# A change to a kernel

A Trainium2 kernel in raw Bass. Each change is traced through the code before it is run; then its result is given, and at the end why.

## The inputs

The reference program's inputs, by name, type and shape:

~~~text
x: float32 [3125, 256]
src: int32 [50000]
dst: int32 [50000]
edge_attr_64: float32 [50000, 64]
L0_gnn_W1: float32 [64, 256]
L0_gnn_b1: float32 [256]
L0_gnn_W2: float32 [256, 256]
L0_gnn_b2: float32 [256]
L0_gnn_U1: float32 [512, 256]
L0_gnn_c1: float32 [256]
L0_gnn_U2: float32 [256, 256]
L0_gnn_c2: float32 [256]
L0_mix_wq: float32 [256, 256]
L0_mix_wk: float32 [256, 256]
L0_mix_wv: float32 [256, 256]
L0_mix_wo: float32 [256, 256]
L0_mix_bo: float32 [256]
L0_mix_ln_k_g: float32 [64]
L0_mix_ln_k_b: float32 [64]
L0_mix_ln_v_g: float32 [64]
L0_mix_ln_v_b: float32 [64]
L0_ffn_gate_w: float32 [256, 16]
L0_ffn_gate_b: float32 [16]
L0_ffn_w1: float32 [16, 256, 512]
L0_ffn_w2: float32 [16, 256, 512]
L0_ffn_w3: float32 [16, 512, 256]
~~~

## The kernel

This version passes the check below. Parts that the changes do not touch are left out, as marked.

~~~python
import concourse.bass as bass
import concourse.mybir as mybir
from contextlib import ExitStack
f32 = mybir.dt.float32
f32r = mybir.dt.float32r
i32 = mybir.dt.int32
ALU = mybir.AluOpType
ACT = mybir.ActivationFunctionType
X = mybir.AxisListType.X
P = 128
N, D, E, RB = 3125, 256, 50000, 64
DC = D // P
NT = -(-N // P)
NP = NT * P
LAST = N - (NT - 1) * P
EG = 512
ET = EG // P
# ... lines 18 to 21 left out
NW = -(-NP // FW)
AW = NW * FW
FAR = 1 << 20
HEADS, HD = 4, 64
NX, HF = 16, 512
HC = HF // P
SB = 256
CH = 6
LAG = 8
TC = 5
HALF = 12
KLAG = 8
CAPB = (2 * N - NX) // SB + NX
# ... lines 35 to 41 stand in the diff
def nothing():
    pass
def ds(start, size):
    return bass.ds(start, size)
def in_pairs(eng, n, body, peeled=False):
    if peeled:
        body(0, 0, 0)
        body(1, 0, 1)
    with eng.Fori(int(peeled), n // 2) as j:
        body(j * 2, j, 0)
        body(j * 2 + 1, j, 1)
    if n % 2:
        body(n - 1, n // 2, 0)
def last_pair(eng, lastp):
    return eng.value_load(lastp[0:1, 0:1], min_val=LOWP - 1, max_val=CAPB // 2 - 2) + 1
def gps_layer(nc, x_d, src_d, dst_d, first_d, rbf_d, W1_d, b1_d, W2_d, b2_d, U1_d, c1_d, U2_d, c2_d,
# ... lines 58 to 64 stand in the diff
            return ctx.enter_context(nc.sbuf_tensor(name, shape, dt))
        def sem(name):
            return ctx.enter_context(nc.semaphore(name))
        ident = sb("ident", [P, P])
# ... lines 69 to 75 stand in the diff
        b1 = sb("b1", [P, DC])
        W2 = sb("W2", [P, DC, D])
        b2bc = sb("b2bc", [P, 2, D])
        U1 = sb("U1", [P, 2 * DC, D])
        c1 = sb("c1", [P, DC])
# ... lines 81 to 90 left out
        xnT = sb("xnT", [P, DC, NP])
        xn = [sb(f"xn{i}", [P, D]) for i in range(2)]
# ... lines 93 to 103 left out
        big = sb("big", [P, NT * 2 * D])
        def part(mem, at, *shape):
            size = 1
            for n in shape:
                size *= n
            ap = mem[:, at:at + size]
            if len(shape) == 3:
                return ap.rearrange("p (a b c) -> p a b c", a=shape[0], b=shape[1])
            return ap if len(shape) == 1 else ap.rearrange("p (a b) -> p a b", a=shape[0])
        kvc = part(big, 0, NT, 2 * D)
        agg = part(big, 0, DC, AW)
        EV = DC * AW
        th = [part(big, EV + ET * D * i, ET, D) for i in range(2)]
        hg = [part(big, EV + ET * D * (2 + i), ET, D) for i in range(2)]
        msg = [part(big, EV + ET * D * (4 + i), ET, D) for i in range(2)]
# ... lines 119 to 124 left out
        xTs = [[part(fr, 6144 + 512 * (2 * i + k), DC, SB) for k in range(2)] for i in range(2)]
        hids = [[part(fr, 8192 + HC * SB * (2 * i + k), HC, SB) for k in range(2)] for i in range(2)]
# ... lines 127 to 138 left out
        idx = [sb(f"idx{i}", [P, ET], i32) for i in range(2)]
# ... lines 140 to 145 left out
        MX = EV + ET * D * 5
        kvt = part(big, MX, DC, P)
        kv_t = part(big, MX + 256, P)
        kv_r = part(big, MX + 384, P)
        A1 = part(big, MX + 512, DC, D)
        kv_s = v_b[:, 0:1]
        sst = [part(hflat, 256 * i, DC, P) for i in range(2)]
        TX = NT * NX
        lg = part(big, EV, NT, NX)
        ohx = [part(big, EV + TX * (1 + k), NT, NX) for k in range(2)]
        m12 = part(big, EV + TX * 3, NT, NX)
        t_a = part(big, EV + TX * 4, NT, NX)
        t_b = part(big, EV + TX * 5, NT, NX)
        t_et = part(big, EV + TX * 6, NX, NT)
        t_in = part(big, EV + TX * 7, NX, NT)
        t_ex = part(big, EV + TX * 8, NX, NT)
        top = part(big, EV + TX * 9, 2, NT)
        n_e = part(big, EV + TX * 9 + 64, NX)
        c_e = part(big, EV + TX * 9 + 80, NX)
        cend = part(big, EV + TX * 9 + 96, NX)
        off = part(big, EV + TX * 9 + 112, NX)
        c_i = sb("c_i", [P, NX], i32)
        texp_f = part(big, EV + TX * 9 + 128, CAPB)
        tcmp = part(big, EV + TX * 10, CAPB, NX)
        onerow = part(big, EV + TX * 10 + CAPB * NX, TX)
        texp = sb("texp", [P, CAPB], i32)
        lastp = sb("lastp", [P, 1], i32)
        posf = part(big, EV + TX * 6 + 0, 2, NT)
        posi = sb("posi", [P, 2, NT], i32)
        bits = part(big, EV + TX * 6 + 64, 2, NT).bitcast(i32)
        lof = part(big, EV + TX * 6 + 128, 2, NT)
        hif = part(big, EV + TX * 6 + 192, 2, NT)
        wts = sb("wts", [P, 2, NT])
# ... lines 179 to 194 stand in the diff
        s_cen = sem("wkv_centred")
        s_x = [sem(f"x_in{i}") for i in range(4)]
        s_edge = sem("edge_tables_in")
        s_src = sem("src_in")
        s_const = sem("constants_made")
# ... lines 200 to 242 left out
        s_x1 = sem("x1_made")
        s_xn2 = sem("xn2_made")
        s_xn2st = [sem(f"xn2_stored{i}") for i in range(2)]
        s_tp2 = sem("xn2_transposed")
        s_xt2 = sem("xt2_copied")
        s_lg = sem("logits_done")
        s_m12 = sem("choices_made")
# ... lines 250 to 256 stand in the diff
        s_win = [[sem(f"w_in{r}{i}") for i in range(2)] for r in range(3)]
        s_wh = [sem(f"w_high{r}") for r in range(3)]
        s_wlo = [sem(f"w_low{r}") for r in range(3)]
        s_sidx = sem("slot_indices_staged")
# ... lines 261 to 265 left out
        s_hdl = sem("expert_hidden_low")
        s_didx = sem("slot_rows_staged")
        s_h = sem("expert_up_done")
        s_g = sem("expert_silu_done")
# ... lines 270 to 278 stand in the diff
        @block.sync
        def _(sp):
            for k, (a, b) in enumerate(((0, HALF // 2), (HALF // 2, HALF), (HALF, NT - 1))):
                sp.dma_start(x[:, a:b, :], x_d[a * P:b * P, :].rearrange("(t p) d -> p t d", p=P)).then_inc(s_x[k], 16)
            sp.wait_ge(s_xpad, 1)
            sp.dma_start(x[0:LAST, NT - 1, :], x_d[(NT - 1) * P:N, :]).then_inc(s_x[3], 16)
            sp.dma_start(dsti, dst_d).then_inc(s_edge, 16)
            sp.dma_start(basei[:, :], first_d.to_broadcast([P, NG])).then_inc(s_edge, 16)
            sp.dma_start(srcs[:, :], src_d).then_inc(s_src, 16)
            def store_xn(t, j, p):
                sp.wait_ge(s_xn, t + 1)
                sp.dma_start(xn_d[ds(t * P, P), :], xn[p][:, :]).then_inc(s_xnst[p], 16)
            in_pairs(sp, NT, store_xn)
            def edges(n0, h0):
                def load(i, j, p):
                    sp.wait_ge(s_rlo, n0 + i + 1)
                    for half in range(2):
                        sp.dma_start(rbf[p][half * RB:(half + 1) * RB, :],
                                     rbf_d[ds(i, 1), :, :].rearrange("a r e -> (a r) e")).then_inc(s_rbf[p], 16)
                in_pairs(sp, NG, load)
            sp.wait_ge(s_flag, 1)
            edges(0, 0)
            left = sp.value_load(flag[0:1, 0:1], min_val=0, max_val=E)
# ... lines 302 to 311 stand in the diff
                for r in range(3):
                    if not first:
                        sp.wait_ge(s_wlo[r], i - 1)
                    if r < 2:
                        for m, w_d in enumerate((w1_d, w2_d)):
                            sp.dma_start(wst[r][p][:, 2 * m:2 * m + 2, :],
                                         w_d[ds(e, 1), :, r * SB:(r + 1) * SB].rearrange("e (c p) h -> p (e c) h", p=P))\
                                .then_inc(s_win[r][p], 16)
                    else:
                        sp.dma_start(wst[r][p], w3_d[ds(e, 1), :, :].rearrange("e (c p) h -> p (e c) h", p=P))\
# ... lines 322 to 324 left out
            end = last_pair(sp, lastp)
            with sp.Fori(1, CAPB // 2) as j:
                with sp.If(end > j - 1):
                    load_w(j * 2, 0)
# ... lines 329 to 340 stand in the diff
            def link(ins):
                steps[0] += 1
                ins.then_inc(s_pc, 1)
                pool.wait_ge(s_pc, steps[0])
            pool.memset(x[:, NT - 1, :], 0.0).then_inc(s_xpad, 1)
            link(pool.memset(ident[:, :], 0.0))
            link(pool.affine_select(out=ident[:, :], in_=ident[:, :], compare_op=ALU.not_equal, fill=1.0,
                                    base=0, pattern=[[-1, P]], channel_multiplier=1))
            link(pool.memset(ones[:, :], 1.0))
            link(pool.affine_select(out=before[:, :], in_=ones[:, :], compare_op=ALU.is_gt, fill=0.0,
# ... lines 351 to 357 stand in the diff
            link(pool.affine_select(out=valid[:, :], in_=ones[:, 0:1], compare_op=ALU.is_gt, fill=0.0,
# ... lines 359 to 365 stand in the diff
            pool.wait_ge(s_par, 16 * NPAR)
            link(pool.tensor_tensor(cb[:, 0, :], cb[:, 0, :], cb[:, 1, :], ALU.add))
            def keep(t, p):
                pool.wait_ge(s_xt, t + 1)
                pool.tensor_copy(xnT[:, :, ds(t * P, P)], xt[p][:, :, :]).then_inc(s_xnT, 1)
                pool.wait_ge(s_xn, t + 1)
                pool.tensor_tensor(x[:, ds(t, 1), :], x[:, ds(t, 1), :], cb[:, 0:1, :], ALU.add).then_inc(s_xcb, 1)
            def scale_v(t, p):
                pool.wait_ge(s_kvr, t + 1)
                pool.wait_ge(s_khp, t + 1)
                pool.tensor_tensor(vhs[p].rearrange("p (h d) -> p h d", d=HD),
                                   kvc[:, ds(t, 1), D:2 * D].rearrange("p a (h d) -> p (a h) d", d=HD),
                                   kvr[:, ds(t * 8 + 4, 4)].unsqueeze(2).to_broadcast([P, 4, HD]), ALU.mult)\
                    .then_inc(s_vh, 1)
            with pool.Fori(0, KLAG // 2) as j:
                keep(j * 2, 0)
                keep(j * 2 + 1, 1)
            with pool.Fori(KLAG // 2, NT // 2) as j:
# ... lines 384 to 388 left out
            with pool.Fori((NT - 1 - KLAG) // 2, NT // 2) as j:
# ... lines 390 to 395 left out
            def edges(n0, h0):
                def gather(i, j, p):
                    pool.wait_ge(s_msg, n0 + i + 1)
                    pool.tensor_copy(idx[p][:, :], srcs[:, ds(i * ET, ET)]).then_inc(s_idx, 1)
                    pool.wait_ge(s_src, 16)
                    pool.wait_ge(s_idx, n0 + i + 1)
                    for s in range(ET):
                        pool.indirect_dma_start(hg[p][:, s, :], None, xn_d[:, :],
                                                bass.IndirectOffsetOnAxis(idx[p][:, s:s + 1], 0))\
                            .then_inc(s_hg[p], 16)
                in_pairs(pool, NG, gather)
# ... lines 407 to 411 left out
            with pool.If(left > 0):
                with pool.Fori(0, NW) as w:
                    edges((w + 1) * NG, (w + 1) * (NG // 2))
            def stage(t, j, p):
# ... lines 416 to 421 stand in the diff
            def gather_slots(i, p):
                pool.wait_ge(s_xsp, i + 1)
                pool.tensor_copy(idx[p][:, 0:2], tab[:, ds(i * 2, 2)]).then_inc(s_sidx, 1)
                pool.wait_ge(s_tabi, 1)
                pool.wait_ge(s_sidx, i + 1)
                for s in range(2):
# ... lines 428 to 454 stand in the diff
                return ap.rearrange("(a n) -> a n", a=1).to_broadcast([parts, n])
            act.dma_start(wkv[:, :, :], wkvT_d.rearrange("(c p) n -> p c n", p=P)).then_inc(s_wkv, 16)
            for dst, src in (
                (W1[0:RB, :], W1_d), (W1[RB:P, :], W1_d), (W2[:, :, :], W2_d.rearrange("(c p) n -> p c n", p=P)),
                (b1[:, :], b1_d),
                (c1[:, :], c1_d),
                (b2bc[:, 0, :], row(b2_d, D)), (b2bc[:, 1, :], row(b2_d, D)),
# ... lines 462 to 465 left out
                (cb[:, 0, :], row(c2_d, D)), (cb[:, 1, :], row(bo_d, D)),
                (kgb[:, 0, 0:HD], row(kg_d, HD)), (kgb[:, 0, HD:P], row(kg_d, HD)),
                (kgb[:, 1, 0:HD], row(kb_d, HD)), (kgb[:, 1, HD:P], row(kb_d, HD)),
# ... lines 469 to 472 left out
                (gw[:, :, :], gw_d.rearrange("(c p) n -> p c n", p=P)), (gb[:, :], row(gb_d, NX)),
# ... lines 474 to 476 left out
            def copy_xt(t, p):
# ... lines 478 to 480 left out
                act.copy(xt[p][:, :, :], ps[:, p, 0:D].rearrange("p (c q) -> p c q", c=DC)).then_inc(s_xt, 1)
            def drain_kv(t, j, p):
                act.wait_ge(s_kv, t + 3)
                act.copy(kvc[:, ds(t, 1), :].rearrange("p a c -> p (a c)"), ps[:, 2 + p, :])
# ... lines 485 to 487 left out
            with act.Fori(0, NT // 2) as j:
# ... lines 489 to 494 left out
            for dst, src in ((W1s[0], W1[:, :]), (W2s[0], W2[:, :, :])):
                act.copy(dst, src).then_inc(s_whi, 1)
            act.sem_inc(s_silu, 4)
            act.wait_ge(s_sq, NT + 2)
            def edges(n0, h0):
                def rbf_high(i, j, p):
                    act.wait_ge(s_rbf[p], (h0 + j + 1) * 32)
                    act.wait_ge(s_w1, (n0 + i) * 2 + 2)
                    act.copy(rbs[p], rbf[p][:, :]).then_inc(s_rhi, 1)
                def silu(i, p):
# ... lines 505 to 510 left out
                    act.copy(h1s[p][0], h1f[:, :, :]).then_inc(s_hhi, 1)
                def tanh(i, p):
                    act.wait_ge(s_zb, (n0 + i) * 2 + 4)
                    act.activation(th[p], th[p], ACT.Tanh, scale=0.5).then_inc(s_th, 1)
# ... lines 515 to 519 left out
                with act.Fori(0, NG // 2 - 2) as j:
# ... lines 521 to 536 left out
            with act.If(left > 0):
                with act.Fori(0, NW) as w:
                    edges((w + 1) * NG, (w + 1) * (NG // 2))
            act.sem_inc(s_us, 2)
            def u1_silu(t, j, p):
                act.wait_ge(s_u1, t + 1)
                act.wait_ge(s_uo, t + 1)
                for m in range(DC):
                    last = act.activation(sst[p][:, m, :], ps[:, p, m * P:(m + 1) * P], ACT.Silu, bias=c1[:, m:m + 1])
                last.then_inc(s_us, 1)
            def copy_xt2(t, p):
                act.wait_ge(s_tp2, t + 3)
                act.wait_ge(s_lg, t + 1)
                act.copy(xt2[p], ps[:, 4 + p, 0:D].rearrange("p (c q) -> p c q", c=DC)).then_inc(s_xt2, 1)
            with act.Fori(0, LAG // 2) as j:
# ... lines 552 to 554 left out
            with act.Fori(LAG // 2, NT // 2) as j:
# ... lines 556 to 559 left out
            with act.Fori((NT - 1 - LAG) // 2, NT // 2) as j:
# ... lines 561 to 565 left out
            act.sem_inc(s_y, 2)
            def w_high(r, i, j, p, first=False):
# ... lines 568 to 570 left out
                act.copy(ws[r][0], wst[r][p]).then_inc(s_wh[r], 1)
            def slots_high(i, p):
                act.wait_ge(s_xsp, i + 3)
                act.wait_ge(s_h, i * 4 + 4)
                act.copy(xTs[p][0], ps[:, 7, :].rearrange("p (c q) -> p c q", c=DC)).then_inc(s_xhi, 1)
# ... lines 576 to 579 left out
            def hid_high(i, p, q):
                act.wait_ge(s_hid, i * 2 + q + 3)
                act.wait_ge(s_o, i + 1)
                act.copy(hids[p][0][:, 2 * q:2 * q + 2, :], hidf[q]).then_inc(s_hdh, 1)
            def copy_y(i, j, p):
# ... lines 585 to 591 stand in the diff
                    w_high(0, i + 1, jn, 1 - p)
                    slots_high(i + 1, 1 - p)
                hid_high(i, p, 0)
                w_high(2, i, j, p, first=(type(i) is int and i == 0))
                if not (type(i) is int and i == 0):
# ... lines 597 to 599 left out
                if not last:
# ... lines 601 to 609 left out
            end = last_pair(act, lastp)
            with act.Fori(2, CAPB // 2 - 1) as j:
                with act.If(end > j):
                    block_steps(j * 2, j, 0, j)
                    block_steps(j * 2 + 1, j, 1, j + 1)
# ... lines 615 to 626 stand in the diff
            def link(ins):
                steps[0] = steps[0] + 1
                ins.then_inc(s_dve, 1)
                dve.wait_ge(s_dve, steps[0])
            def rsqrt(y, v, a, b):
                link(dve.tensor_scalar(a.bitcast(i32), v.bitcast(i32), 1, None, ALU.arith_shift_right))
                link(dve.tensor_scalar(y.bitcast(i32), a.bitcast(i32), -1.0, MAGIC, ALU.mult, ALU.add))
                for _ in range(3):
                    link(dve.tensor_tensor(a, y, y, ALU.mult))
                    link(dve.scalar_tensor_tensor(b, a, -0.5, v, ALU.mult, ALU.mult))
                    link(dve.scalar_tensor_tensor(y, b, 1.5, y, ALU.add, ALU.mult))
            def layer_stats(t, n):
                a, b, v = v_a[:, 0:n], v_b[:, 0:n], v_c[:, 0:n]
                q = slice(t, t + n)
                link(dve.tensor_tensor(a, st6[:, q, 1], st6[:, q, 4], ALU.add))
                link(dve.tensor_scalar(mean[:, q], a, 0.5, None, ALU.mult))
                link(dve.tensor_tensor(a, st6[:, q, 1], st6[:, q, 4], ALU.subtract))
                link(dve.tensor_tensor(b, a, a, ALU.mult))
                link(dve.tensor_tensor(a, st6[:, q, 2], st6[:, q, 5], ALU.add))
                link(dve.tensor_scalar(b, b, 0.25, EPS, ALU.mult, ALU.add))
                link(dve.scalar_tensor_tensor(v, a, 1.0 / D, b, ALU.mult, ALU.add))
# ... lines 648 to 650 left out
            for k in range(2):
                dve.wait_ge(s_x[k], 16)
                for t in range(k * HALF // 2, (k + 1) * HALF // 2):
                    last = stats(t)
            link(last)
            layer_stats(0, HALF)
            def make_xn(t, j, p, ready, stored, used):
# ... lines 658 to 660 left out
                dve.tensor_scalar(xn[p][:, :], x[:, t, :], mean[:, t:t + 1], rstd[:, t:t + 1],
                                  ALU.subtract, ALU.mult).then_inc(ready, 1)
            def centre_wkv():
                dve.wait_ge(s_wkv, 16)
                heads = wkv[:, :, :].rearrange("p c (h d) -> p (c h) d", d=HD)
                link(dve.tensor_reduce(v_p[:, :], heads, X, ALU.add))
                link(dve.tensor_scalar(v_p[:, :], v_p[:, :], 1.0 / HD, None, ALU.mult))
                link(dve.tensor_tensor(heads, heads, v_p[:, :].unsqueeze(2).to_broadcast([P, DC * 8, HD]), ALU.subtract))
                dve.sem_inc(s_cen, 1)
            def sum_sq(t, p):
                dve.wait_ge(s_kvd, t + 3)
                dve.tensor_reduce(ssq[:, t * 8:t * 8 + 8], sq[p].rearrange("p (h d) -> p h d", d=HD), X, ALU.add)\
                    .then_inc(s_sq, 1)
            def kv_rstd(a, b):
                dve.wait_ge(s_sq, b + 2)
                q, n = slice(a * 8, b * 8), (b - a) * 8
                link(dve.tensor_scalar(v_c[:, 0:n], ssq[:, q], 1.0 / HD, EPS, ALU.mult, ALU.add))
                rsqrt(kvr[:, q], v_c[:, 0:n], v_a[:, 0:n], v_b[:, 0:n])
                dve.sem_inc(s_kvr, b - a)
            def scale_k(t, p):
                dve.wait_ge(s_khp, t + 1)
                dve.tensor_tensor(khs[p][:, :, 0:P].rearrange("p j (h d) -> p j h d", d=HD),
                                  kvc[:, t, 0:D].rearrange("p (j h d) -> p j h d", j=2, d=HD),
                                  kvr[:, t * 8:t * 8 + 4].rearrange("p (j h) -> p j h", j=2).unsqueeze(3)
                                  .to_broadcast([P, 2, 2, HD]), ALU.mult).then_inc(s_kh, 1)
            def edge_tables():
# ... lines 687 to 689 left out
                link(dve.tensor_scalar(basef[:, :], basef[:, :], 0.0, float(AW - W), ALU.max, ALU.min))
                link(dve.tensor_copy(basei[:, :], basef[:, :]))
                link(dve.tensor_tensor(rel[:, :].rearrange("p (g s) -> p g s", s=ET),
                                       dstf[:, :].rearrange("p (g s) -> p g s", s=ET),
                                       basef[:, :].unsqueeze(2).to_broadcast([P, NG, ET]), ALU.subtract))
                link(dve.tensor_scalar(cover, rel[:, :], 0.0, None, ALU.is_ge))
                link(dve.scalar_tensor_tensor(cover, rel[:, :], float(W), cover, ALU.is_lt, ALU.mult))
            def edges_left():
                link(dve.scalar_tensor_tensor(cover, dstf[:, :], 1.0, cover, ALU.add, ALU.mult))
                link(dve.tensor_tensor(dstf[:, :], dstf[:, :], cover, ALU.subtract))
                link(dve.tensor_scalar(cover, dstf[:, :], 0.0, None, ALU.is_ge))
                link(dve.scalar_tensor_tensor(cover, dstf[:, :], float(N), cover, ALU.is_lt, ALU.mult))
# ... lines 702 to 710 left out
            for t in range(NT + KLAG):
# ... lines 712 to 739 left out
                if t == NT + 3:
                    dve.wait_ge(s_whi, 2)
                    dve.tensor_tensor(W1s[1], W1[:, :], W1s[0].bitcast(f32), ALU.subtract)
                    dve.tensor_tensor(W2s[1], W2[:, :, :], W2s[0].bitcast(f32), ALU.subtract).then_inc(s_wlow, 1)
# ... lines 744 to 770 left out
            def edges(n0, h0, w_n, base, rel_t, mix=(nothing, nothing, nothing)):
# ... lines 772 to 776 left out
                def h1_low(i, p):
                    dve.wait_ge(s_hhi, n0 + i + 1)
                    dve.tensor_tensor(h1s[p][1], h1f[:, :, :], h1s[p][0].bitcast(f32), ALU.subtract).then_inc(s_hlo, 1)
                def bias(i, p):
                    for b in range(2):
                        dve.wait_ge(s_w2, (n0 + i) * 2 + 5 + b)
                        dve.tensor_tensor(th[p][:, 2 * b:2 * b + 2, :],
                                          ps[:, 2 + b, :].rearrange("p (s d) -> p s d", s=2),
                                          b2bc[:, :, :], ALU.add).then_inc(s_zb, 1)
# ... lines 786 to 794 left out
                def add_window(i, p):
                    at = base(i)
# ... lines 797 to 799 left out
                    dve.scalar_tensor_tensor(a, ps[:, 4 + p, 0:DC * w_n].rearrange("p (c w) -> p c w", c=DC), 0.5,
                                             a, ALU.mult, ALU.add).then_inc(s_agg, 1)
# ... lines 802 to 822 left out
                with dve.Fori(1, NG // 2 - 2) as j:
# ... lines 824 to 828 left out
            edges(0, 0, W, lambda i: dve.value_load(basei[0:1, ds(i, 1)], min_val=0, max_val=AW - W), rel,
                  (mix_kv, mix_a1, mix_m))
            left = dve.value_load(flag[0:1, 0:1], min_val=0, max_val=E)
            with dve.If(left > 0):
                with dve.Fori(0, NW) as w:
                    edges((w + 1) * NG, (w + 1) * (NG // 2), FW, lambda i: w * FW, dstf)
                    dve.tensor_scalar(dstf[:, :], dstf[:, :], float(FW), None, ALU.subtract).then_inc(s_cov, 1)
# ... lines 836 to 839 left out
            dve.sem_inc(s_x1, 2)
            def x1(t, j, p):
                dve.wait_ge(s_uo, t + 3)
                xr = x[:, ds(t, 1), :].rearrange("p a d -> p (a d)")
                dve.tensor_tensor(xr, ps[:, 2 + p, 0:D], xr, ALU.add).then_inc(s_x1, 1)
            def xn2(t, j, p):
                make_xn(t, j, p, s_xn2, s_xn2st, s_tp2)
            for t0 in range(0, NT, CH):
                for t in range(t0, min(t0 + CH, NT)):
                    x1(t, t // 2, t % 2)
                    if t > t0:
                        stats(t - 1)
                    if t0:
                        xn2(t - CH, (t - CH) // 2, t % 2)
                    dve.wait_ge(s_x1, t + 3)
                link(stats(t))
                layer_stats(t0, t + 1 - t0)
            for t in range(NT - CH, NT):
                xn2(t, t // 2, t % 2)
            dve.wait_ge(s_lg, NT + 2)
            link(dve.tensor_tensor(lg, ps[:, 6, 0:TX].rearrange("p (t e) -> p t e", e=NX),
                                   gb[:, :].unsqueeze(1).to_broadcast([P, NT, NX]), ALU.add))
            io = iota[:, 0:NX].unsqueeze(1).to_broadcast([P, NT, NX])
            for k in range(2):
                m = top[:, k, :]
                link(dve.tensor_reduce(m, lg, X, ALU.max))
                link(dve.tensor_tensor(t_a, lg, m.unsqueeze(2).to_broadcast([P, NT, NX]), ALU.is_equal))
                link(dve.tensor_scalar(t_a, t_a, -float(NX), float(NX), ALU.mult, ALU.add))
                link(dve.tensor_tensor(t_a, t_a, io, ALU.add))
                link(dve.tensor_reduce(v_a[:, 0:NT], t_a, X, ALU.min))
                link(dve.tensor_tensor(ohx[k], io, v_a[:, 0:NT].unsqueeze(2).to_broadcast([P, NT, NX]), ALU.is_equal))
                if k == 0:
                    link(dve.scalar_tensor_tensor(lg, ohx[0], -3e38, lg, ALU.mult, ALU.add))
            link(dve.tensor_tensor(exw[:, :], top[:, 1, :], top[:, 0, :], ALU.subtract))
            dve.sem_inc(s_dif, 1)
            for k in range(2):
                link(dve.tensor_scalar(ohx[k][:, NT - 1, :], ohx[k][:, NT - 1, :], valid[:, 0:1], None, ALU.mult))
            link(dve.tensor_tensor(m12, ohx[0], ohx[1], ALU.add))
            dve.sem_inc(s_m12, 1)
            dve.wait_ge(s_ex, 1)
# ... lines 880 to 885 stand in the diff
            ff = lambda ap: ap.rearrange("p a b -> p (a b)")
            link(dve.tensor_tensor_scan(ff(t_in), onerow, ff(t_et), 0.0, ALU.mult, ALU.add))
            link(dve.tensor_tensor(t_ex, t_in, t_et, ALU.subtract))
            link(dve.tensor_tensor(n_e, t_in[:, :, NT - 1], t_ex[:, :, 0], ALU.subtract))
            link(dve.tensor_scalar(c_i[:, :], n_e, float(SB - 1), None, ALU.add))
            link(dve.tensor_scalar(c_i[:, :], c_i[:, :], SB.bit_length() - 1, None, ALU.arith_shift_right))
            link(dve.tensor_copy(c_e, c_i[:, :]))
            link(dve.tensor_tensor_scan(cend, onerow[:, 0:NX], c_e, 0.0, ALU.mult, ALU.add))
            link(dve.tensor_tensor(off, cend, c_e, ALU.subtract))
            link(dve.scalar_tensor_tensor(off, off, float(SB), t_ex[:, :, 0], ALU.mult, ALU.subtract))
            link(dve.tensor_tensor(t_a, t_ex.rearrange("p e t -> p t e"),
                                   off.unsqueeze(1).to_broadcast([P, NT, NX]), ALU.add))
            link(dve.tensor_tensor(t_a, ps[:, 0, 0:TX].rearrange("p (t e) -> p t e", e=NX), t_a, ALU.add))
            for k in range(2):
                link(dve.tensor_tensor(t_b, ohx[k], t_a, ALU.mult))
                link(dve.tensor_reduce(posf[:, k, :], t_b, X, ALU.add))
# ... lines 902 to 905 left out
            link(dve.tensor_copy(hif, bits))
            link(dve.tensor_tensor(tcmp, cend.unsqueeze(1).to_broadcast([P, CAPB, NX]),
                                   iota[:, 0:CAPB].unsqueeze(2).to_broadcast([P, CAPB, NX]), ALU.is_le))
            link(dve.tensor_reduce(texp_f, tcmp, X, ALU.add))
            link(dve.tensor_scalar(texp[:, :], texp_f, float(NX - 1), None, ALU.min))
            link(dve.tensor_scalar(lastp[:, :], cend[:, NX - 1:NX], -3.0, None, ALU.add))
            dve.tensor_scalar(lastp[:, :], lastp[:, :], 1, None, ALU.arith_shift_right).then_inc(s_texp, 1)
            def onehots(c, j, p):
                def each(ap, n):
# ... lines 915 to 936 stand in the diff
            def w_low(r, i, p):
                dve.wait_ge(s_wh[r], i + 1)
                dve.tensor_tensor(ws[r][1], wst[r][p], ws[r][0].bitcast(f32), ALU.subtract).then_inc(s_wlo[r], 1)
            def slots_low(i, p):
                dve.wait_ge(s_xhi, i + 1)
                dve.tensor_tensor(xTs[p][1], ps[:, 7, :].rearrange("p (c q) -> p c q", c=DC),
                                  xTs[p][0].bitcast(f32), ALU.subtract).then_inc(s_xlo, 1)
            def hidden(i, p, q):
                dve.wait_ge(s_h, i * 4 + 8 + 2 * q + 2)
                dve.wait_ge(s_g, i * 2 + q + 1)
                dve.tensor_tensor(hidf[q], gate[q].rearrange("p (k s) -> p k s", k=2),
                                  ps[:, 2 + q, :].rearrange("p (k s) -> p k s", k=2), ALU.mult).then_inc(s_hid, 1)
            def hidden_low(i, p, q):
                dve.wait_ge(s_hdh, i * 2 + q + 1)
                h = slice(2 * q, 2 * q + 2)
                dve.tensor_tensor(hids[p][1][:, h, :], hidf[q], hids[p][0][:, h, :].bitcast(f32), ALU.subtract)\
                    .then_inc(s_hdl, 1)
            def block_steps(i, p, last=False):
                hidden(i, p, 0)
                if not last:
# ... lines 957 to 962 left out
                if not last:
# ... lines 964 to 968 left out
            end = last_pair(dve, lastp)
            with dve.Fori(0, CAPB // 2 - 1) as j:
                with dve.If(end > j):
                    block_steps(j * 2, 0)
# ... lines 973 to 986 stand in the diff
            pe.wait_ge(s_const, 1)
            pe.sem_inc(s_tp, 2)
            pe.sem_inc(s_kv, 2)
            def transpose_xn(t, p, bank, ready, made, copied=None):
                pe.wait_ge(made, t + 1)
                if copied is not None:
                    pe.wait_ge(*copied)
                for c in range(DC):
                    last = pe.transpose(ps[:, bank + p, c * P:(c + 1) * P], xn[p][:, c * P:(c + 1) * P], ident[:, :])
                last.then_inc(ready, 1)
            def project(t, p):
                pe.wait_ge(s_xt, t + 1)
                pe.wait_ge(s_kvd, t + 1)
                for c in range(DC):
                    last = mm(ps[:, 2 + p, :], xt[p][:, c, :], wkv[:, c, :], start=c == 0, stop=c == DC - 1)
                last.then_inc(s_kv, 1)
            pe.sem_inc(s_khp, 2)
            def sum_kv(t, p, start=False, stop=False):
                pe.wait_ge(s_kh, t + 1)
                pe.wait_ge(s_vh, t + 1)
                for c in range(DC):
                    mm(ps[:, 4 + c, 0:P + 1], vhs[p][:, c * P:(c + 1) * P], khs[p][:, c, 0:P + 1], start=start, stop=stop)
                mm(ps[:, 6, 0:D].rearrange("p (c d) -> p c d", c=DC), ones[:, :], khs[p][:, :, 0:P],
# ... lines 1010 to 1023 left out
            with pe.Fori(1, KLAG // 2) as j:
                norm_pair(j, sums=False)
            norm_pair(KLAG // 2, start=True)
            with pe.Fori(KLAG // 2 + 1, NT // 2) as j:
# ... lines 1028 to 1032 left out
            mm(ps[:, 7, 0:1], ones[:, :], left_p[:, :], start=True, stop=True).then_inc(s_cov, 1)
            with pe.Fori((NT - 1 - KLAG) // 2, NT // 2) as j:
# ... lines 1035 to 1043 left out
            def mix_a1():
                pe.wait_ge(s_mv, 1)
                for c in range(DC):
                    last = mm(ps[:, 4, c * D:(c + 1) * D], kvt[:, c, :], woT[:, c, :], start=True, stop=True)
                last.then_inc(s_mx, 1)
                pe.wait_ge(s_flag, 1)
            def mix_m():
                pe.wait_ge(s_mv, 2)
                for m in range(DC):
                    for c in range(DC):
                        last = mm(ps[:, 5, m * D:(m + 1) * D], wq[:, c, m * P:(m + 1) * P], A1[:, c, :],
                                  start=c == 0, stop=c == DC - 1)
                last.then_inc(s_mx, 1)
            def edges(n0, h0, w_n, mix=(nothing, nothing)):
                def up(i, p):
                    pe.wait_ge(s_rlo, n0 + i + 3)
                    for m in range(DC):
                        pe.wait_ge(s_silu, (n0 + i) * 2 + m + 1)
                        for k in range(2):
                            last = mm(ps[:, 6 * p + m, :], W1s[k][:, m * P:(m + 1) * P], rbs[p],
                                      start=k == 0, stop=k == 1)
                        last.then_inc(s_w1, 1)
                def gates(i, p):
                    pe.wait_ge(s_hlo, n0 + i + 2)
                    for s in range(ET):
                        if s % 2 == 0:
                            pe.wait_ge(s_zb, (n0 + i) * 2 + s // 2 + 1)
                        for c in range(DC):
                            for a, b in PARTS:
                                last = mm(ps[:, 2 + s // 2, (s % 2) * D:(s % 2 + 1) * D],
                                          h1s[p][a][:, c, s * P:(s + 1) * P], W2s[b][:, c, :],
                                          start=c == 0 and (a, b) == PARTS[0], stop=c == DC - 1 and (a, b) == PARTS[-1])
                        if s % 2:
                            last.then_inc(s_w2, 1)
                def scatter(i, p):
                    pe.wait_ge(s_msg, n0 + i + 3)
                    pe.wait_ge(s_agg, n0 + i + 1)
                    for c in range(DC):
                        for s in range(ET):
                            last = mm(ps[:, 4 + p, c * w_n:(c + 1) * w_n], msg[p][:, s, c * P:(c + 1) * P],
                                      oh[p][:, s, 0:w_n], start=s == 0, stop=s == ET - 1)
                    last.then_inc(s_sc, 1)
# ... lines 1086 to 1109 left out
            with pe.If(left > 0):
                with pe.Fori(0, NW) as w:
# ... lines 1112 to 1115 left out
            def node_up(t, p):
                pe.wait_ge(s_us, t + 1)
                for m in range(DC):
                    for k in range(2 * DC):
                        src = (xnT if k < DC else agg)[:, k % DC, ds(t * P, P)]
                        last = mm(ps[:, p, m * P:(m + 1) * P], U1[:, k, m * P:(m + 1) * P], src,
                                  start=k == 0, stop=k == 2 * DC - 1)
                last.then_inc(s_u1, 1)
            def node_down(t, p):
                pe.wait_ge(s_us, t + 3)
                pe.wait_ge(s_xnc, t + 1)
                for k in range(2 * DC):
                    lhs, rhs = (sst[p][:, k, :], U2[:, k, :]) if k < DC else (xt[p][:, k - DC, :], M[:, k - DC, :])
                    last = mm(ps[:, 2 + p, 0:D], lhs, rhs, start=k == 0, stop=k == 2 * DC - 1)
                last.then_inc(s_uo, 1)
            pe.sem_inc(s_tp2, 2)
            pe.sem_inc(s_lg, 2)
            def transpose_xn2(t, p):
                transpose_xn(t, p, 4, s_tp2, s_xn2, (s_xt2, t - 1) if not (type(t) is int and t < 2) else None)
            def gate_logits(t, p):
                pe.wait_ge(s_xt2, t + 1)
                for c in range(DC):
                    last = mm(ps[:, 6, ds(t * NX, NX)], xt2[p][:, c, :], gw[:, c, :], start=c == 0, stop=c == DC - 1)
                last.then_inc(s_lg, 1)
            def update(t, p):
                pe.wait_ge(s_x1, t + 1)
                node_down(t, p)
            node_up(0, 0)
            with pe.Fori(0, LAG // 2) as j:
# ... lines 1145 to 1155 left out
            with pe.Fori(LAG // 2 + 1, NT // 2) as j:
# ... lines 1157 to 1165 left out
            with pe.Fori((NT - 1 - LAG) // 2, NT // 2) as j:
# ... lines 1167 to 1171 left out
            gate_logits(NT - 2, 1)
            gate_logits(NT - 1, 0)
            pe.wait_ge(s_m12, 1)
            mf = m12.rearrange("p t e -> p (t e)")
            mm(ps[:, 0, 0:TX], before[:, :], mf, start=True, stop=True)
# ... lines 1177 to 1185 stand in the diff
            place(1, 1)
            with pe.Fori(1, NT // TC - 1) as j:
                place(j * 2, 0)
                place(j * 2 + 1, 1)
            place(2 * NT // TC - 2, 0)
            place(2 * NT // TC - 1, 1, stop=True)
# ... lines 1192 to 1195 left out
            def turn(i, j, p):
                pe.wait_ge(s_xs[p], (j + 1) * 32)
                pe.wait_ge(s_xlo, i + 1)
                for s in range(2):
                    for c in range(DC):
                        last = pe.transpose(ps[:, 7, c * SB + s * P:c * SB + (s + 1) * P],
                                            xs[p][:, s, c * P:(c + 1) * P], ident[:, :])
                last.then_inc(s_xsp, 1)
            def expert_up(i, p, q):
# ... lines 1205 to 1207 left out
                for m in range(2):
                    for k in range(2):
                        for c in range(DC):
                            for a, b in PARTS:
                                last = mm(ps[:, 2 * m + q, k * SB:(k + 1) * SB],
                                          ws[q][a][:, 2 * m + c, k * P:(k + 1) * P], xTs[p][b][:, c, :],
                                          start=c == 0 and (a, b) == PARTS[0], stop=c == DC - 1 and (a, b) == PARTS[-1])
                    last.then_inc(s_h, 1)
            def expert_down(i, p):
                pe.wait_ge(s_wlo[2], i + 1)
                pe.wait_ge(s_hdl, i * 2 + 2)
                pe.wait_ge(s_y, i + 1)
                for s in range(2):
                    for k in range(HC):
                        for a, b in PARTS:
                            last = mm(ps[:, 4 + p, s * D:(s + 1) * D], hids[p][a][:, k, s * P:(s + 1) * P],
                                      ws[2][b][:, k, :],
                                      start=k == 0 and (a, b) == PARTS[0], stop=k == HC - 1 and (a, b) == PARTS[-1])
                last.then_inc(s_o, 1)
# ... lines 1227 to 1231 left out
            end = last_pair(pe, lastp)
            with pe.Fori(0, CAPB // 2 - 1) as j:
                with pe.If(end > j):
# ... lines 1235 to 1242 left out
            expert_up(end * 2 + 1, 1, 0)
            expert_down(end * 2, 0)
            expert_up(end * 2 + 1, 1, 1)
            expert_down(end * 2 + 1, 1)
# ... lines 1247 to 1279 left out
~~~

## The check

Each version is built for the chip and then run in the instruction-level simulator with its race detector on. The run must end, and the outputs must be finite and agree with the reference within bounds. A version can fail by a data race, a semaphore race, a deadlock, NaN or inf, wrong values, a read of memory that it has not written, or a refusal by the build. The simulator fills memory that was never written with NaN and refuses most reads of bytes that still belong to an earlier tile. The race detector takes semaphore waits and drains, with what follows from them, as order. Queue order serves between TensorE's matmuls and transposes, except in the row-tile case below; on another engine it does not order a compute instruction's write after an earlier compute instruction's read, whatever the distance. It also counts as data races, when nothing orders them, two engines on one PSUM bank and 32-partition quadrant, reads included; two matmuls from different row tiles of one tiling mode into one bank and quadrant; and two Pool instructions in which different Q7 cores both read or both write the same 16 partitions, the cores being counted from each operand's start partition. A wait on an engine's compute instruction covers its earlier compute instructions. Most reads of SBUF or PSUM bytes last written under another tensor's name are refused, padding included.

## Change 1, to the kernel above

~~~diff
--- before.py
+++ after.py
@@ -35,7 +35,6 @@
 CAPB += CAPB % 2
 LOWP = (2 * N - 1) // (2 * SB)
 NS = CAPB * SB // P
-PK = 4096
 PARTS = ((0, 0), (0, 1), (1, 0))
 EPS = 1e-5
 MAGIC = 1597463007.0
@@ -58,7 +57,7 @@
               wq_d, wkvT_d, woT_d, bo_d, kg_d, kb_d, vg_d, vb_d, gw_d, gb_d, w1_d, w2_d, w3_d, out_d):
     xn_d = nc.dram_tensor("xn_rows", (NP, D), f32).ap()
     xn2_d = nc.dram_tensor("xn2_rows", (NP, D), f32).ap()
-    y_d = nc.dram_tensor("expert_rows", (2 * NP + CAPB * SB, D), f32).ap()
+    acc_d = nc.dram_tensor("out_rows", (NP + SB, D), f32).ap()
     ctx = ExitStack()
     with ctx:
         def sb(name, shape, dt=f32):
@@ -69,7 +68,7 @@
         ones = sb("ones", [P, P])
         before = sb("before", [P, P])
         iota = sb("iota", [P, FW])
-        slot = sb("slot", [P, NS])
+        spare = sb("spare", [P, NS])
         valid = sb("valid", [P, 1])
         tok = sb("tok", [P, 2, NT])
         W1 = sb("W1", [P, D])
@@ -179,16 +178,17 @@
         exw = sb("exw", [P, NT])
         tab = sb("tab", [P, NS], i32)
         dest = sb("dest", [P, NS], i32)
-        tf = [part(big, EV + TX * 3 + 128 * i, NS) for i in range(3)]
+        wslot = sb("wslot", [P, NS])
+        tf = [part(big, EV + TX * 3 + 128 * i, NS) for i in range(2)]
         wst = [[part(big, 1024 * (2 * r + i), 4, D) for i in range(2)] for r in range(3)]
         xfl = xnT[:, :, :].rearrange("p c n -> p (c n)")
         tA = [part(xfl, 1024 * i, TC, P) for i in range(2)]
-        tB = [part(xfl, 2048 + 1024 * i, TC, NS) for i in range(2)]
+        tB = [part(xfl, 2048 + 1024 * i, TC, 2 * NS) for i in range(2)]
+        tE = [part(xfl, 4096 + 512 * i, TC, NS) for i in range(2)]
         xs = [part(xfl, 512 * i, 2, D) for i in range(2)]
         gate = [part(xfl, 1024 + 512 * i, 512) for i in range(2)]
         hidf = [part(xfl, 2048 + 512 * i, 2, SB) for i in range(2)]
         ys = [part(xfl, 3072 + 512 * i, 2, D) for i in range(2)]
-        y = part(big, 0, NT, 2, D)
         ps = ctx.enter_context(nc.psum_tensor("ps", [P, 8, 512], f32))
         s_par = sem("params_in")
         s_wkv = sem("wkv_in")
@@ -250,7 +250,9 @@
         s_cnt = sem("choices_counted")
         s_dif = sem("logit_gap_made")
         s_ex = sem("gap_exp_done")
-        s_hot = sem("slot_onehots_made")
+        s_eq = sem("slot_onehots_made")
+        s_hot = sem("slot_tokens_made")
+        s_hotw = sem("slot_weights_made")
         s_tab = sem("slot_table_done")
         s_tabi = sem("slot_table_kept")
         s_texp = sem("block_experts_ready")
@@ -270,9 +272,8 @@
         s_hid = sem("expert_hidden_made")
         s_o = sem("expert_down_done")
         s_y = sem("expert_out_copied")
-        s_yst = [sem(f"expert_rows_stored{i}") for i in range(2)]
-        s_yg = [sem(f"pair_rows_in{i}") for i in range(-(-NT // CH))]
-        s_fin = sem("out_made")
+        s_acc = sem("x1_stored")
+        s_yst = [sem(f"expert_rows_added{i}") for i in range(2)]
         s_out = sem("out_stored")
         block = ctx.enter_context(nc.Block())
         NPAR = 23
@@ -302,10 +303,21 @@
             with sp.If(left > 0):
                 with sp.Fori(0, NW) as w:
                     edges((w + 1) * NG, (w + 1) * (NG // 2))
-            def store_xn2(t, j, p):
-                sp.wait_ge(s_xn2, t + 1)
-                sp.dma_start(xn2_d[ds(t * P, P), :], xn[p][:, :]).then_inc(s_xn2st[p], 16)
-            in_pairs(sp, NT, store_xn2)
+            for t0 in range(0, NT, CH):
+                if t0:
+                    with sp.Fori((t0 - CH) // 2, t0 // 2) as j:
+                        for p in range(2):
+                            sp.wait_ge(s_xn2, j * 2 + p + 1)
+                            sp.dma_start(xn2_d[ds((j * 2 + p) * P, P), :], xn[p][:, :]).then_inc(s_xn2st[p], 16)
+                n = min(CH, NT - t0)
+                sp.wait_ge(s_x1, t0 + n + 2)
+                sp.dma_start(acc_d[t0 * P:(t0 + n) * P, :].rearrange("(t p) d -> p t d", p=P), x[:, t0:t0 + n, :])\
+                    .then_inc(s_acc, 16)
+                if t0 == 0:
+                    sp.dma_start(acc_d[NP:, :].rearrange("(t p) d -> p t d", p=P), x[:, 0:SB // P, :])\
+                        .then_inc(s_acc, 16)
+            sp.wait_ge(s_xn2, NT)
+            sp.dma_start(xn2_d[(NT - 1) * P:NT * P, :], xn[0][:, :]).then_inc(s_xn2st[0], 16)
             sp.wait_ge(s_texp, 1)
             def load_w(i, p, first=False):
                 e = sp.value_load(texp[0:1, ds(i, 1)], min_val=0, max_val=NX - 1)
@@ -329,12 +341,8 @@
                     load_w(j * 2 + 1, 1)
             for p in range(2):
                 sp.wait_ge(s_yst[p], 32 * end + 32)
-            for c, t0 in enumerate(range(0, NT, CH)):
-                n, rows = (CH, P) if t0 + CH < NT else (NT - t0, LAST)
-                for k in range(2):
-                    at = k * NP + t0 * P
-                    sp.dma_start(y[0:rows, t0:t0 + n, k, :],
-                                 y_d[at:at + n * rows, :].rearrange("(t p) d -> p t d", t=n)).then_inc(s_yg[c], 16)
+            sp.dma_start(out_d[:, :], acc_d[0:N, :]).then_inc(s_out, 16)
+            sp.wait_ge(s_out, 16)
         @block.gpsimd
         def _(pool):
             steps = [0]
@@ -351,7 +359,7 @@
                                     base=0, pattern=[[1, P]], channel_multiplier=-1))
             link(pool.iota(iota[:, :], [[1, FW]], base=0, channel_multiplier=0,
                            allow_small_or_imprecise_dtypes=True))
-            link(pool.iota(tok[:, :, :], [[PK, 2], [P, NT]], base=1, channel_multiplier=1,
+            link(pool.iota(tok[:, :, :], [[0, 2], [P, NT]], base=1, channel_multiplier=1,
                            allow_small_or_imprecise_dtypes=True))
             link(pool.affine_select(out=tok[:, :, :], in_=tok[:, :, :], compare_op=ALU.is_gt, fill=0.0,
                                     base=N, pattern=[[0, 2], [-P, NT]], channel_multiplier=-1))
@@ -359,7 +367,7 @@
                                     base=LAST, pattern=[[0, 1]], channel_multiplier=-1))
             for p in range(2):
                 link(pool.memset(khs[p][:, :, P:P + 2], 1.0))
-            link(pool.iota(slot[:, :], [[P, NS]], base=2 * NP, channel_multiplier=1,
+            link(pool.iota(spare[:, :], [[0, CAPB], [P, SB // P]], base=NP, channel_multiplier=1,
                            allow_small_or_imprecise_dtypes=True))
             pool.sem_inc(s_const, 1)
             pool.sem_inc(s_xnT, 2)
@@ -416,6 +424,13 @@
                 pool.wait_ge(s_uo, t + 1)
                 pool.tensor_copy(xt[p][:, :, :], xnT[:, :, ds(t * P, P)]).then_inc(s_xnc, 1)
             in_pairs(pool, NT, stage)
+            def weigh(c, j, p):
+                pool.wait_ge(s_eq, c + 1)
+                pool.wait_ge(s_tab, c + 1)
+                pool.tensor_tensor(tB[p][:, :, NS:2 * NS], tE[p],
+                                   wts[:, :, :].rearrange("p k t -> p (k t)")[:, ds(c * TC, TC)].unsqueeze(2)
+                                   .to_broadcast([P, TC, NS]), ALU.mult).then_inc(s_hotw, 1)
+            in_pairs(pool, 2 * NT // TC, weigh)
             for p in range(2):
                 pool.wait_ge(s_xn2st[p], 16 * ((NT + 1 - p) // 2))
             pool.wait_ge(s_tabi, 1)
@@ -428,27 +443,35 @@
                     pool.indirect_dma_start(xs[p][:, s, :], None, xn2_d[:, :],
                                             bass.IndirectOffsetOnAxis(idx[p][:, s:s + 1], 0))\
                         .then_inc(s_xs[p], 16)
-            def scatter_slots(i, p):
+            def scatter_slots(i, jp, p):
                 pool.wait_ge(s_y, i + 3)
+                if not (type(i) is int and i == 0):
+                    pool.wait_ge(s_yst[1 - p], (jp + p) * 32)
                 pool.tensor_copy(idx[p][:, 2:4], dest[:, ds(i * 2, 2)]).then_inc(s_didx, 1)
                 pool.wait_ge(s_tabi, 1)
                 pool.wait_ge(s_didx, i + 3)
                 for s in range(2):
-                    pool.indirect_dma_start(y_d[:, :], bass.IndirectOffsetOnAxis(idx[p][:, 2 + s:3 + s], 0),
-                                            ys[p][:, s, :], None).then_inc(s_yst[p], 16)
+                    pool.indirect_dma_start(acc_d[:, :], bass.IndirectOffsetOnAxis(idx[p][:, 2 + s:3 + s], 0),
+                                            ys[p][:, s, :], None, compute_op=ALU.add).then_inc(s_yst[p], 16)
             pool.sem_inc(s_didx, 2)
             for i in range(4):
                 gather_slots(i, i % 2)
             pool.wait_ge(s_texp, 1)
             end = last_pair(pool, lastp)
-            with pool.Fori(2, CAPB // 2) as j:
+            pool.wait_ge(s_acc, 16 * (-(-NT // CH) + 1))
+            gather_slots(4, 0)
+            scatter_slots(0, 0, 0)
+            gather_slots(5, 1)
+            scatter_slots(1, 0, 1)
+            with pool.Fori(3, CAPB // 2) as j:
                 with pool.If(end > j - 1):
                     gather_slots(j * 2, 0)
-                    scatter_slots(j * 2 - 4, 0)
+                    scatter_slots(j * 2 - 4, j - 2, 0)
                     gather_slots(j * 2 + 1, 1)
-                    scatter_slots(j * 2 - 3, 1)
-            for i in range(4):
-                scatter_slots(end * 2 - 2 + i, i % 2)
+                    scatter_slots(j * 2 - 3, j - 2, 1)
+            for k in range(2):
+                scatter_slots(end * 2 - 2 + 2 * k, end - 1 + k, 0)
+                scatter_slots(end * 2 - 1 + 2 * k, end - 1 + k, 1)
         @block.scalar
         def _(act):
             def row(ap, n, parts=P):
@@ -585,7 +608,10 @@
                 act.wait_ge(s_o, i + 3)
                 if not (type(i) is int and i == p):
                     act.wait_ge(s_yst[p], j * 32)
-                act.copy(ys[p], ps[:, 4 + p, :].rearrange("p (s d) -> p s d", s=2)).then_inc(s_y, 1)
+                for s in range(2):
+                    last = act.activation(ys[p][:, s, :], ps[:, 4 + p, s * D:(s + 1) * D], ACT.Copy,
+                                          scale=wslot[:, ds(i * 2 + s, 1)])
+                last.then_inc(s_y, 1)
             def block_steps(i, j, p, jn, last=False):
                 silu_g(i, 0)
                 if not last:
@@ -615,12 +641,6 @@
             block_steps(end * 2, end, 0, end)
             block_steps(end * 2 + 1, end, 1, end + 1, last=True)
             copy_y(end * 2 + 1, end, 1)
-            for t0 in range(0, NT, CH):
-                n, rows = (CH, P) if t0 + CH < NT else (NT - t0, LAST)
-                act.wait_ge(s_fin, t0 + n)
-                act.dma_start(out_d[t0 * P:t0 * P + n * rows, :].rearrange("(t p) d -> p t d", t=n),
-                              x[0:rows, t0:t0 + n, :]).then_inc(s_out, 16)
-            act.wait_ge(s_out, 16 * -(-NT // CH))
         @block.vector
         def _(dve):
             steps = [0]
@@ -880,6 +900,7 @@
             link(dve.tensor_scalar(v_a[:, 0:NT], exw[:, :], 1.0, None, ALU.add))
             link(dve.reciprocal(wts[:, 0, :], v_a[:, 0:NT]))
             link(dve.tensor_tensor(wts[:, 1, :], wts[:, 0, :], exw[:, :], ALU.mult))
+            link(dve.tensor_scalar(wts[:, :, NT - 1], wts[:, :, NT - 1], valid[:, 0:1], None, ALU.mult))
             dve.wait_ge(s_cnt, 1)
             link(dve.memset(onerow, 1.0))
             link(dve.tensor_copy(t_et, ps[:, 1, 0:TX].rearrange("p (t e) -> p e t", e=NX)))
@@ -915,22 +936,20 @@
                     return ap.rearrange("p k t -> p (k t)")[:, ds(c * TC, TC)].unsqueeze(2).to_broadcast([P, TC, n])
                 dve.wait_ge(s_tab, c + 1)
                 dve.tensor_tensor(tA[p], iota[:, 0:P].unsqueeze(1).to_broadcast([P, TC, P]), each(lof, P), ALU.is_equal)
-                dve.tensor_tensor(tB[p], iota[:, 0:NS].unsqueeze(1).to_broadcast([P, TC, NS]), each(hif, NS),
-                                  ALU.is_equal).then_inc(s_hot, 1)
-                dve.wait_ge(s_hot, c * 2 + 1)
-                dve.tensor_tensor(tB[p], tB[p], each(tok[:, :, :], NS), ALU.mult).then_inc(s_hot, 1)
+                dve.tensor_tensor(tE[p], iota[:, 0:NS].unsqueeze(1).to_broadcast([P, TC, NS]), each(hif, NS),
+                                  ALU.is_equal).then_inc(s_eq, 1)
+                dve.wait_ge(s_eq, c + 1)
+                dve.tensor_tensor(tB[p][:, :, 0:NS], tE[p], each(tok[:, :, :], NS), ALU.mult).then_inc(s_hot, 1)
             in_pairs(dve, 2 * NT // TC, onehots)
             dve.wait_ge(s_tab, 2 * NT // TC + 2)
-            held, second, row = tf
+            held, row = tf
+            link(dve.tensor_copy(wslot[:, :], ps[:, 2, NS:2 * NS]))
             link(dve.tensor_scalar(held, ps[:, 2, 0:NS], 1.0, None, ALU.is_ge))
-            link(dve.tensor_scalar(second, ps[:, 2, 0:NS], float(PK + 1), None, ALU.is_ge))
             link(dve.tensor_tensor(row, ps[:, 2, 0:NS], held, ALU.subtract))
-            link(dve.scalar_tensor_tensor(row, second, -float(PK), row, ALU.mult, ALU.add))
             link(dve.tensor_copy(tab[:, :], row))
-            link(dve.scalar_tensor_tensor(row, second, float(NP), row, ALU.mult, ALU.add))
-            link(dve.tensor_tensor(row, row, slot[:, :], ALU.subtract))
+            link(dve.tensor_tensor(row, row, spare[:, :], ALU.subtract))
             link(dve.tensor_tensor(row, row, held, ALU.mult))
-            link(dve.tensor_tensor(dest[:, :], row, slot[:, :], ALU.add))
+            link(dve.tensor_tensor(dest[:, :], row, spare[:, :], ALU.add))
             dve.sem_inc(s_tabi, 1)
             dve.sem_inc(s_hid, 2)
             dve.sem_inc(s_xlo, 1)
@@ -973,14 +992,6 @@
                     block_steps(j * 2 + 1, 1)
             block_steps(end * 2, 0)
             block_steps(end * 2 + 1, 1, last=True)
-            for c, t0 in enumerate(range(0, NT, CH)):
-                dve.wait_ge(s_yg[c], 32)
-                for k in range(2):
-                    if k:
-                        dve.wait_ge(s_x1, 2 + NT + min(t0 + CH, NT))
-                    for t in range(t0, min(t0 + CH, NT)):
-                        dve.scalar_tensor_tensor(x[:, t, :], y[:, t, k, :], wts[:, k, t:t + 1], x[:, t, :],
-                                                 ALU.mult, ALU.add).then_inc(s_fin if k else s_x1, 1)
         @block.tensor
         def _(pe):
             mm = pe.matmul
@@ -1177,9 +1188,10 @@
             mm(ps[:, 1, 0:TX], ones[:, :], mf, start=True, stop=True).then_inc(s_cnt, 1)
             pe.sem_inc(s_tab, 2)
             def place(c, p, start=False, stop=False):
-                pe.wait_ge(s_hot, c * 2 + 2)
+                pe.wait_ge(s_hot, c + 1)
+                pe.wait_ge(s_hotw, c + 1)
                 for k in range(TC):
-                    last = mm(ps[:, 2, 0:NS], tA[p][:, k, :], tB[p][:, k, :],
+                    last = mm(ps[:, 2, 0:2 * NS], tA[p][:, k, :], tB[p][:, k, :],
                               start=start and k == 0, stop=stop and k == TC - 1)
                 last.then_inc(s_tab, 1)
             place(0, 0, start=True)
~~~

### Trace

1. The hunks in order.
 - `PK` goes.
 - `y_d` becomes `acc_d`, NP+SB rows. `slot` becomes `spare`.
 - `wslot` is new, `tf` shrinks to two parts, `tB` widens to 2·NS, `tE` is new at `xfl` 4096, and `y` goes.
 - Semaphores: `s_eq`, `s_hotw` and `s_acc` are new; `s_yg` and `s_fin` go.
 - SP stores xn2 in groups of CH, stores x1 into `acc_d`, and makes one final copy to `out_d`.
 - Pool: iotas for `tok` and `spare`, a new `weigh`, a scatter with `compute_op=ALU.add`, and a peeled j=2.
 - ACT: `copy_y` scales by `wslot`; the output DMAs go.
 - DVE: `wts` is masked by `valid`, the one-hots change, `wslot` is copied from PSUM bank 2, and the final mix goes.
 - PE: `place` writes 2·NS columns of bank 2.

2. Constants: NT=25, NP=3200, LAST=53. CAPB = 6234//256+16 = 40, NS=80, TC=5, ten chunks, LOWP=12. The bank 2 output is 160 fp32, within one bank. `tB[i]` needs 800 words of 1024. `tE` covers 4096–4495 and 4608–5007 of the 6400 in `xfl`. `tf` ends at 128+80=208, inside the old `m12`. Everything fits. `wslot` adds 320 bytes per partition; the total cannot be formed with allocations left out.

3. SP's new order: could it deadlock with DVE? At t0=0 SP waits `s_x1` ≥ 8. The counter starts at 2, and `x1(0..5)` bring it to 8 with no xn2 among them. At t0=6 SP stores xn2 tiles 0–5, which DVE makes at t=6..11. `xn2(2)` needs the store of tile 0, already on offer. At t0=12, `xn2(6)` needs the store of tile 4, which SP issued before its wait for `s_x1` ≥ 14, the count after x1(11). At t0=24 SP stores tiles 18–23; DVE makes 18 in its loop and 19–24 in its tail, neither of which waits on `s_acc`. SP then waits 24+1+2=27, met by x1(24), and stores tile 24 from `xn[0]`. Counts are 13 and 12, matching Pool's `16 * ((NT + 1 - p) // 2)`. No cycle.

4. Who fills `acc_d`? Five chunks cover rows 0–3199, and `acc_d[NP:, :]` takes x tiles 0 and 1 after `s_x1` ≥ 8. That is six DMAs, 96, and Pool waits `16 * (-(-NT // CH) + 1)` = 96 before any scatter. Every row an add reads has therefore been written. Tile 24's pad rows begin with `pool.memset(x[:, NT - 1, :], 0.0)` and are updated on all partitions. The removed DVE mix was x's only later writer, so the stores have no writer racing them.

5. One-hots, chunk c, p=c%2. DVE waits `s_tab` ≥ c+1, with a base of 2 from PE; at c=2 that is 3, after place(0). Could `tE[0]` be overwritten while `weigh(0)` reads it? place(0) waited `s_hotw` ≥ 1, so weigh(0) was done. At c=9 the wait is 10, which is place(7), same buffer. `weigh` reads `tE` after `s_eq` ≥ c+1 and writes columns NS: of `tB` after `s_tab` ≥ c+1. DVE's second op waits `s_eq` on its own engine and writes the other columns. `s_hot` follows the `tA` write on DVE, so place's two waits cover all three writers. The final wait, 12, is 2+10.

6. Does the new use of `xfl` 4096 up collide with late readers of `xnT`? DVE waited `s_cnt`, set by a PE matmul after every `node_up`; Pool's `stage` reads were awaited through `s_xnc` in `node_down`. Closed. Pool's `weigh` operands are all SBUF starting at partition 0, so no cross-core sharing arises. Pool now stands in `weigh` before `gather_slots`; the gathers already needed `s_tabi`, which follows the table, so nothing waits backwards.

7. Pad tokens: `ohx` for them is masked, so `posf` gets zero and they point at slot 0. Their `tok` is 0, but their weights would add to slot 0's weight. The new `dve.tensor_scalar(wts[:, :, NT - 1], ... valid[:, 0:1]` zeroes those, and it is linked before `s_eq`. Slot 0 stays right.

8. Table values: `tok` = token+1, the same for both choices. `held` tests ≥ 1, row = token, and `tab` is 0 for empty slots. `dest` = (row−spare)·held+spare, and `spare` is 3200+128s+p: rows 3200–3455 of 3456. The weight column is one product with 1.0 plus zeros. `wslot` is copied from bank 2 after `s_tab` ≥ 12 and linked before `s_tabi`. ACT reads it after s_tabi → gather → turn → experts → `s_o`, so it is written first. Its largest index, i=39, s=1, is 79.

9. ACT operands: `ACT.Copy` reads `[P, D]` PSUM and writes SBUF with a `[P, 1]` fp32 scale. The Trainium skill's ScalarE page allows scale as a per-partition pointer. `s_y` still rises once per block, on the second activation, which covers the first.

10. Accumulating scatter: the skill's DMA page warns that repeated rows in one DMA, or overlapping accumulates in flight, lose additions. Within a block there is one expert. The two choices of a token have different experts because of the `-3e38` mask, so tokens are unique; spare rows differ over s and p. The two DMAs of one block thus touch disjoint rows. Between blocks: block 1 (jp=0, p=1) waits `s_yst[0]` ≥ 32, which is block 0 in full. Block 2 (jp=1, p=0) waits `s_yst[1]` ≥ 32. Block 3 waits `s_yst[0]` ≥ 64. In the loop j=3 gives blocks 2 and 3 with jp=1, as required. Could a later block's increments fill an earlier count? Block i on the same p is issued only after block i−1 completed, which itself waited for i−2. Exact.

11. Ends: `end` ≥ 12 from `min_val=LOWP - 1`, so the unconditional gathers 4 and 5 are in use. The loop runs j=3..end, scattering through 2·end−3; the tail does 2·end−2 to 2·end+1 with jp end−1 and end. Each `s_yst[p]` finishes at 32·(end+1), which equals SP's `32 * end + 32`. Gather and scatter order at j=2 is unchanged. `copy_y` waits `s_yst[p]` for two blocks back, and Pool's new wait is met by DMAs already issued. `idx[p][:, 2:4]` is rewritten after `s_y`, hence after block i−2's scatter.

12. Final copy: SP reads `acc_d[0:N]` after both counters. Its 3125 rows are far below 65,535 descriptors. SP waits `s_out` 16; ACT's removed wait leaves no orphan.

13. Build legality: the accumulate is issued from Pool, as the skill requires. The `spare` iota uses a [40, 2] pattern over a flat `[P, 80]` output; counts agree at 80, and whether the builder wants matching ranks is not settled by the printed lines. PSUM: only DVE reads the slot table in bank 2, before `s_tabi`; later PE writes there follow the gathers.

14. Weighing: no ordering, value or coverage fault was found. The riskiest new access is the read-modify-write of `acc_d`, closed by `pool.wait_ge(s_yst[1 - p], (jp + p) * 32)` together with unique rows in a block. Left over are small build risks, the iota shape and the 320 bytes. A pass is expected.

Verdict before the run: it passes the check (chance of passing: 82 in 100).

### Result

The version passed the check.

## Why change 1 passed

A near version deadlocked:

~~~text
DeadlockException: Deadlock detected!
simulate(): machine quiescent with 5 timeline(s) still parked — deadlock:
  Core 0: DVE waits for SP, SP waits for DVE.
  The program has branches, so an instruction said to be still to come may never run.
  Core 0: DVE is stuck at I-3323 (EventSemaphore, just before kernel.py:681): xn2_stored0 (Sem158) is 0 and must be >= 16. SP I-197 (DMACopy, kernel.py:318) would add 16, but comes 5 instructions after I-180, where SP is stuck; 4 more instructions would add to it.
[cut]
~~~

From that version to this one:

~~~diff
--- before.py
+++ after.py
@@ -305,4 +305,9 @@
                     edges((w + 1) * NG, (w + 1) * (NG // 2))
             for t0 in range(0, NT, CH):
+                if t0:
+                    with sp.Fori((t0 - CH) // 2, t0 // 2) as j:
+                        for p in range(2):
+                            sp.wait_ge(s_xn2, j * 2 + p + 1)
+                            sp.dma_start(xn2_d[ds((j * 2 + p) * P, P), :], xn[p][:, :]).then_inc(s_xn2st[p], 16)
                 n = min(CH, NT - t0)
                 sp.wait_ge(s_x1, t0 + n + 2)
@@ -312,9 +317,4 @@
                     sp.dma_start(acc_d[NP:, :].rearrange("(t p) d -> p t d", p=P), x[:, 0:SB // P, :])\
                         .then_inc(s_acc, 16)
-                if t0:
-                    with sp.Fori((t0 - CH) // 2, t0 // 2) as j:
-                        for p in range(2):
-                            sp.wait_ge(s_xn2, j * 2 + p + 1)
-                            sp.dma_start(xn2_d[ds((j * 2 + p) * P, P), :], xn[p][:, :]).then_inc(s_xn2st[p], 16)
             sp.wait_ge(s_xn2, NT)
             sp.dma_start(xn2_d[(NT - 1) * P:NT * P, :], xn[0][:, :]).then_inc(s_xn2st[0], 16)
~~~

The easiest place to break was SP's single in-order stream, which now carries both x1 and xn2 stores while DVE interleaves `x1(t, ...)` with `xn2(t - CH, ...)`.

In the near version, SP at t0=6 first meets `sp.wait_ge(s_x1, t0 + n + 2)`, here 14, a count reached only after `x1(11)`. DVE at t=8 has brought `s_x1` to 2+9=11 and enters `xn2(2)`. That reuses `xn[0]` and so waits for tile 0's store; the message shows this wait: `xn2_stored0` is 0 and must be at least 16. The DMACopy that would add 16 comes after the instruction where SP is stuck. The cut message does not name SP's wait, but the code leaves only the 14-wait: `s_x1` is past 8, and tile 0, for which the store's own wait asks, is made. DVE cannot reach `x1(9)`, so the cycle is closed.

This version puts the `sp.Fori((t0 - CH) // 2, t0 // 2)` loop before that wait. Tiles 0 to 5 are stored as DVE makes them at t=6 to 11, so DVE reaches `x1(11)`. The rule comes from the code and the message: a wait holds back every later instruction on SP.

The accumulates of different blocks are separately ordered by `pool.wait_ge(s_yst[1 - p], (jp + p) * 32)`, which meets the DMA page's demand to wait for the earlier DMA's semaphore.

On a chip. No chip run of this version is shown, and a pass in the simulator leaves that open.

The trace in hindsight. The forecast was right. Step 3 decided it: it put the xn2 stores ahead of the 14-wait and recounted 8, 14 and 27 correctly, though it never spelled out the cycle that the opposite order closes. Step 10 closed the other real risk, with 32, 32 and 64 for blocks 1, 2 and 3. The result settles step 13's doubt on the `spare` iota's rank and step 2's unformed space total. Step 3 rests on the reuse wait in `make_xn`, whose lines are left out; the near version's message confirms that wait.

To carry over. When one engine issues the DMAs of two streams fed by an engine that interleaves them, check that no wait for a later item of one stream stands before the store that frees the other stream's buffer.
